# A change to a kernel

A Trainium2 kernel in Tile for eight cores. Each change is traced through the code before it is run; then its result is given, and at the end why.

## The inputs

From the reference program:

~~~python
kernel_name = 'mk_decoder_postln_d1_seqx_r4_aee5e3'
~~~

The reference program's inputs, by name, type and shape, before any split over the cores:

~~~text
x: bfloat16 [8, 256, 256]
ctx_1024: bfloat16 [8, 256, 256]
L0_attn_A_log: bfloat16 [256, 16]
L0_attn_W_B: bfloat16 [16, 256]
L0_attn_W_C: bfloat16 [256, 16]
L0_attn_D_skip: bfloat16 [256]
L0_attn_log_dt: bfloat16 [256]
L0_attn_W_in: bfloat16 [512, 256]
L0_attn_b_in: bfloat16 [512]
L0_attn_W_out: bfloat16 [256, 256]
L0_attn_b_out: bfloat16 [256]
L0_attn_ln_g: bfloat16 [256]
L0_attn_ln_b: bfloat16 [256]
L0_xattn_igate_w: bfloat16 [8, 768]
L0_xattn_igate_b: bfloat16 [8]
L0_xattn_fgate_w: bfloat16 [8, 768]
L0_xattn_fgate_b: bfloat16 [8]
L0_xattn_norm_w: bfloat16 [256]
L0_ffn_gate_w: bfloat16 [6, 256]
L0_ffn_gate_b: bfloat16 [6]
L0_ffn_ew1: bfloat16 [6, 256, 256]
L0_ffn_ew2: bfloat16 [6, 256, 256]
L0_ffn_ew3: bfloat16 [6, 256, 256]
L0_ffn_fc1: bfloat16 [256, 256]
L0_ffn_fc2: bfloat16 [256, 256]
L0_ffn_fc3: bfloat16 [256, 256]
~~~

## The kernel

This version passes the check below.

~~~python
import math
import numpy as np
import concourse.bass as bass
import concourse.tile as tile
from concourse import mybir
BF = mybir.dt.bfloat16
FH = mybir.dt.float16
F32 = mybir.dt.float32
ALU = mybir.AluOpType
AF = mybir.ActivationFunctionType
X = mybir.AxisListType.X
def input_shard_spec():
    b = (("core_a", "core_b", "hbm"), None, None)
    return {"x": b, "ctx_1024": b}
def _consts():
    import ml_dtypes
    p = np.arange(128)
    bf = ml_dtypes.bfloat16
    h16 = np.float16
    cat = lambda *a: np.concatenate([np.ascontiguousarray(x).view(np.uint16) for x in a], 1).view(bf)
    idn = (p[:, None] == p[None, :]).astype(np.float32)
    flip = ((p[:, None] // 32 == p[None, :] // 32) & (p[:, None] % 32 + p[None, :] % 32 == 31)).astype(h16)
    tau = np.concatenate([-8.0 * np.arange(32), -1.0 * np.arange(8)])[None, :].repeat(128, 0)
    dm = np.zeros((128, 4, 16))
    for g in range(4):
        dm[p, g, 4 * g + p // 32] = 1.0
    caus = (np.arange(32)[None, :] + p[:, None] % 32 >= 31).astype(h16)
    one = cat(idn.astype(bf), flip, tau.astype(bf), dm.reshape(128, 64).astype(bf), caus)
    up = (np.arange(256)[None, :] >= p[:, None]).astype(h16)
    neg = np.where(p[None, :] >= p[:, None], 0.0, -30000.0).astype(bf)
    hm = (p[:, None] // 32 == np.arange(4)[None, :]).astype(bf)
    two = cat(idn.astype(h16), -idn.astype(h16), up, neg, (2 * idn).astype(bf), hm)
    s8 = np.zeros((72, 1024))
    s8[64:72] = np.repeat(np.eye(8), 128, axis=1)
    s8[0:8] = -s8[64:72]
    s8[32:40] = -s8[64:72]
    s8 = s8.astype(bf)
    return one, two, s8
def kernel(tc, ins, outs):
    nc = tc.nc
    V, S, P, T = nc.vector, nc.scalar, nc.gpsimd, nc.tensor
    I = {k.replace("L0_", ""): v for k, v in ins.items()}
    scratch = nc.dram_tensor("toep_scratch", [32 + 16 * 256], FH)
    c1, c2, c3 = _consts()
    c1d, c2d, c3d = (nc.inline_tensor(c, f"kconst{i}") for i, c in enumerate((c1, c2, c3)))
    with tc.sbuf_pool(name="cst", bufs=1) as cp, tc.sbuf_pool(name="wrk", bufs=1) as wp, tc.sbuf_pool(
        name="rot", bufs=4
    ) as rp, tc.psum_pool(name="ps", bufs=5) as pp, tc.psum_pool(name="pf", bufs=2) as pf, tc.psum_pool(name="pj", bufs=1) as pj:
        def sb(shape, dt, name):
            return wp.tile(shape, dt, name=name)
        def ps(shape, dt, name):
            return pp.tile(shape, dt, name=name, tag="ps")
        def ps2(shape, dt, name):
            return pf.tile(shape, dt, name=name, tag="pf")
        with tc.manual_schedule():
            body(nc, tc, I, scratch, (c1d, c2d, c3d), cp, sb, rp, ps, ps2, pj, outs[0])
def body(nc, tc, I, scratch, cdram, cp, sb, rp, ps, ps2, pj, out):
    V, S, P, T = nc.vector, nc.scalar, nc.gpsimd, nc.tensor
    Q, A = nc.sync, nc.scalar
    def load(q, name, shape, src, dt=BF):
        t = cp.tile(shape, dt, name=name)
        q.dma_start(out=t[:], in_=src)
        return t
    def load_t(name, src):
        t = cp.tile([128, src.shape[1] // 128, src.shape[0]], BF, name=name)
        Q.dma_start_transpose(out=t[:], in_=src)
        return t
    tokv = lambda a: a[0, :, :].rearrange("(c p) d -> p c d", p=128)
    mat = lambda a: a[:, :].rearrange("(c p) d -> p c d", p=128)
    S.preload_act_table_set("natural_log_exp_and_others")
    alog = load(Q, "alog", [128, 2, 16], I["attn_A_log"][:, :].rearrange("(c p) s -> p c s", p=128))
    ldt = load(Q, "ldt", [128, 2], I["attn_log_dt"][:].rearrange("(c p) -> p c", p=128))
    x_sb = load(Q, "x_sb", [128, 2, 256], tokv(I["x"]))
    cst = load(Q, "cst", [128, 392], cdram[0][:, :])
    vec = cp.tile([5, 256], BF, name="vec")
    for i, n in enumerate(["attn_ln_g", "attn_ln_b", "attn_D_skip"]):
        P.dma_start(out=vec[i : i + 1, :], in_=I[n][:].unsqueeze(0))
    P.dma_start(out=vec[3:5, :], in_=I["attn_b_in"][:].rearrange("(r d) -> r d", r=2))
    winT = load_t("winT", I["attn_W_in"][:, :])
    wb = load(Q, "wb", [16, 256], I["attn_W_B"][:, :])
    cst2 = load(Q, "cst2", [128, 772], cdram[1][:, :])
    zpad = cp.tile([1, 32], FH, name="zpad")
    V.memset(zpad[:], 0.0)
    Q.dma_start(out=scratch[0:32].unsqueeze(0), in_=zpad[:])
    ctx = load(Q, "ctx", [128, 2, 256], tokv(I["ctx_1024"]))
    wc = load(Q, "wc", [128, 2, 16], I["attn_W_C"][:, :].rearrange("(c p) s -> p c s", p=128))
    order = [6, 0, 1, 2, 3, 4, 5]
    wS = [cp.tile([128, 2, 256], BF, name=f"wS{k}") for k in range(3)]
    wE = [cp.tile([128, 2, 1536], BF, name=f"wE{k}") for k in range(3)]
    def wT(e, k, dc, lo, n):
        return wS[k][:, dc, lo : lo + n] if e == 6 else wE[k][:, dc, 256 * e + lo : 256 * e + lo + n]
    idb = cst[:, 0:128]
    flp = cst[:, 128:256].bitcast(FH)
    tau = cst[:, 256:296]
    dmask = cst[:, 296:360].rearrange("p (g s) -> p g s", g=4)
    caus = cst[:, 360:392].bitcast(FH)
    idh = cst2[:, 0:128].bitcast(FH)
    idn = cst2[:, 128:256].bitcast(FH)
    upw = cst2[:, 256:512].bitcast(FH)
    neg = cst2[:, 512:640]
    two = cst2[:, 640:768]
    hmask = cst2[:, 768:772]
    def cpy(e, o, i):
        if e is S:
            S.copy(out=o, in_=i)
        else:
            e.tensor_copy(out=o, in_=i)
    jk = cp.tile([128, 512], BF, name="jk")
    V.memset(jk[:], 0.0)
    def ps3(shape, dt, name):
        return pj.tile(shape, dt, name=name, tag="pj")
    def warm(n):
        jp = ps3([128, 512], F32, "jp")
        for _ in range(n):
            T.matmul(jp[:], jk[:, 0:128], jk[:], start=True, stop=True)
    def ln_rs(mv, name):
        rs = sb([128, 2], F32, name + "_rs")
        S.activation(out=rs[:], in_=mv[:, :, 1], func=AF.Ln, bias=eps5[:])
        S.activation(out=rs[:], in_=rs[:], func=AF.Exp, scale=-0.5)
        return rs
    def ln_stat(mv, c, src, name):
        st = sb([128, 6], F32, f"{name}{c}_st")
        V.bn_stats(out=st[:], in_=src)
        return lambda: V.bn_aggr(out=mv[:, c, :], in_=st[:])
    def ln_stats(mv, srcs, name):
        for f in [ln_stat(mv, c, s, name) for c, s in enumerate(srcs)]:
            f()
    def ln_apply(o, src, mv, rs, c):
        V.tensor_scalar(out=o, in0=src, scalar1=mv[:, c, 0:1], scalar2=rs[:, c : c + 1], op0=ALU.subtract, op1=ALU.mult)
    eps5 = cp.tile([128, 1], F32, name="eps5")
    V.memset(eps5[:], 1e-5)
    ones16 = cp.tile([128, 16], F32, name="ones16")
    V.memset(ones16[:], 1.0 / 256)
    big = cp.tile([72, 256], BF, name="big")
    V.memset(big[:], 3e38)
    lg8 = cp.tile([128, 2, 8], F32, name="lg8")
    V.memset(lg8[:], -1e30)
    lnb = sb([128, 1], F32, "lnb")
    V.memset(lnb[:], 0.5 * math.log(32.0))
    ngs = cp.tile([128, 256], BF, name="ngs")
    V.memset(ngs[:], 0.0)
    V.memset(ngs[64:72, :], 1.0)
    sel = cp.tile([128, 8, 128], BF, name="sel")
    V.memset(sel[64:128], 0.0)
    nm = sb([128, 256], BF, "nm")
    V.memset(nm[:], 0.0)
    xmT = sb([128, 256], FH, "xmT")
    V.memset(xmT[:], 0.0)
    wcT = sb([128, 256], BF, "wcT")
    V.memset(wcT[:], 0.0)
    rt = [cp.tile([128, 4, 128], BF, name=f"rt{k}") for k in range(4)]
    avg = cp.tile([128, 128], BF, name="avg")
    V.memset(avg[:], 1.0 / 128)
    vaug = sb([128, 2, 8, 65], FH, "vaug")
    V.memset(vaug[:, :, :, 32], 1.0)
    onesb = cp.tile([128, 128], BF, name="onesb")
    V.memset(onesb[:], 1.0)
    warm(9)
    mv0 = sb([128, 2, 2], F32, "ln0_mv")
    lac = sb([128, 2, 17], F32, "lac")
    ela = sb([128, 2, 17], F32, "ela")
    earg = sb([128, 2, 16, 40], F32, "earg")
    pta = sb([128, 2, 16, 32], FH, "pta")
    ptb = sb([128, 2, 16, 8], FH, "ptb")
    V.tensor_scalar(out=lac[:, :, 16], in0=ldt[:], scalar1=math.log(1e-4), scalar2=0.0, op0=ALU.max, op1=ALU.min)
    V.scalar_tensor_tensor(out=lac[:, :, 0:16], in0=alog[:], scalar=30.0, in1=lac[:, :, 16:17].to_broadcast([128, 2, 16]), op0=ALU.min, op1=ALU.add)
    S.activation(out=ela[:], in_=lac[:], func=AF.Exp)
    V.tensor_scalar(out=ela[:, :, 0:16], in0=ela[:, :, 0:16], scalar1=-math.log(1e-8), scalar2=1e-8, op0=ALU.min, op1=ALU.max)
    for c in range(2):
        (V, P)[c].tensor_tensor(
            out=earg[:, c],
            in0=ela[:, c, 0:16].unsqueeze(2).to_broadcast([128, 16, 40]),
            in1=tau.unsqueeze(1).to_broadcast([128, 16, 40]),
            op=ALU.mult,
        )
    ln_stats(mv0, [x_sb[:, 0, :], x_sb[:, 1, :]], "ln0")
    S.activation(out=pta[:, 0], in_=earg[:, 0, :, 0:32], func=AF.Exp)
    S.activation(out=ptb[:, 0], in_=earg[:, 0, :, 32:40], func=AF.Exp)
    S.activation(out=pta[:, 1], in_=earg[:, 1, :, 0:32], func=AF.Exp)
    S.activation(out=ptb[:, 1], in_=earg[:, 1, :, 32:40], func=AF.Exp)
    wps = ps([128, 2, 16], BF, "wps")
    for c in range(2):
        T.transpose(wps[:, c, :], wb[:, c * 128 : c * 128 + 128], idb[0:16, 0:16])
    wbT = sb([128, 2, 16], BF, "wbT")
    V.tensor_copy(out=wbT[:], in_=wps[:])
    aps_ = ps([128, 4, 4, 8], F32, "aps")
    for c in range(2):
        for g in range(4):
            T.matmul(aps_[:, g], pta[:, c, 4 * g : 4 * g + 4, :], ptb[:, c, 4 * g : 4 * g + 4, :], start=c == 0 and g == 0, stop=c == 1, skip_group_check=True)
    a_sb = sb([128, 4, 8], FH, "a_sb")
    for s in range(4):
        r = slice(32 * s, 32 * s + 32)
        V.tensor_scalar(out=a_sb[r], in0=aps_[r, :, s, :], scalar1=1.0 / 256, scalar2=None, op0=ALU.mult)
    Q.dma_start(out=bass.AP(scratch, 32, [[8, 128], [1024, 4], [1, 8]]), in_=a_sb[:])
    ctxT = load_t("ctxT", I["ctx_1024"][0, :, :])
    gw = cp.tile([16, 768], BF, name="gw")
    Q.dma_start(out=gw[0:8, :], in_=I["xattn_igate_w"][:, :])
    Q.dma_start(out=gw[8:16, :], in_=I["xattn_fgate_w"][:, :])
    toep = cp.tile([128, 4, 256], FH, name="toep")
    for s in range(4):
        Q.dma_start(out=toep[32 * s : 32 * s + 32], in_=bass.AP(scratch, 256 * s + 1, [[1, 32], [1024, 4], [1, 256]]))
    woutT = load_t("woutT", I["attn_W_out"][:, :])
    wout = load(Q, "wout", [128, 2, 256], mat(I["attn_W_out"]))
    xT = load_t("xT", I["x"][0, :, :])
    mgw = load(Q, "mgw", [6, 256], I["ffn_gate_w"][:, :])
    mgb = load(Q, "mgb", [128, 6], I["ffn_gate_b"][:].partition_broadcast(128))
    for k in range(3):
        Q.dma_start_transpose(out=wS[k][:], in_=I[f"ffn_fc{k + 1}"][:, :])
    for k in range(3):
        Q.dma_start_transpose(out=wE[k][:], in_=I[f"ffn_ew{(1, 3, 2)[k]}"][:, :, :].rearrange("e i d -> (e i) d"))
    vps = ps([128, 2, 6], BF, "vps")
    for c in range(2):
        T.transpose(vps[:, c, 0:5], vec[:, c * 128 : c * 128 + 128], idb[0:5, 0:5])
    vc = sb([128, 2, 5], F32, "vcols")
    V.tensor_copy(out=vc[:], in_=vps[:, :, 0:5])
    LG, LB, DSK, BI0, BI1 = range(5)
    rs0 = ln_rs(mv0, "ln0")
    xh = sb([128, 2, 256], FH, "xh")
    for c in range(2):
        ln_apply(xh[:, c, :], x_sb[:, c, :], mv0, rs0, c)
    dd = sb([128, 2, 128], FH, "dd")
    for c in range(2):
        P.tensor_scalar(out=dd[:, c, :], in0=idh, scalar1=vc[:, c, DSK : DSK + 1], scalar2=None, op0=ALU.mult)
    vec2 = load(P, "vec2", [128, 2], I["attn_b_out"][:].rearrange("(c p) -> p c", p=128))
    xps = ps([128, 2, 256], FH, "xps")
    for c in range(2):
        for dc in range(2):
            T.transpose(xps[:, dc, c * 128 : c * 128 + 128], xh[:, c, dc * 128 : dc * 128 + 128], flp)
    xnT = sb([128, 2, 256], FH, "xnT")
    for dc in range(2):
        V.tensor_scalar(out=xnT[:, dc, :], in0=xps[:, dc, :], scalar1=vc[:, dc, LG : LG + 1], scalar2=vc[:, dc, LB : LB + 1], op0=ALU.mult, op1=ALU.add)
    xpT = sb([128, 2, 256], FH, "xpT")
    zT = sb([128, 2, 256], FH, "zT")
    xpr = sb([128, 2, 8, 4, 32], FH, "xpr")
    def proj(m):
        q = ps([128, 2, 256], F32, f"xz{m}")
        for ec in range(2):
            for dc in range(2):
                T.matmul(q[:, ec, :], winT[:, dc, 256 * m + ec * 128 : 256 * m + ec * 128 + 128], xnT[:, dc, :], start=dc == 0, stop=dc == 1)
        return q
    q = proj(0)
    b = vc[:, :, BI0 : BI0 + 1]
    V.tensor_scalar(out=xpT[:, 0, :], in0=q[:, 0, :], scalar1=b[:, 0], scalar2=None, op0=ALU.add)
    S.activation(out=xpT[:, 1, :], in_=q[:, 1, :], func=AF.Identity, bias=b[:, 1])
    S.preload_act_table_set("silu_and_others")
    for dc in range(2):
        V.tensor_copy(out=xpr[:, dc], in_=xpT[:, dc, :].rearrange("p (j t) -> p j t", j=8).unsqueeze(2).to_broadcast([128, 8, 4, 32]))
    mis = ps([128, 256], BF, "mis")
    for c in range(2):
        T.transpose(mis[0:16, c * 128 : c * 128 + 128], wc[:, c, :], idb)
    gwT = sb([128, 6, 16], BF, "gwT")
    dps = ps([16, 1], F32, "dps")
    for c in range(2):
        T.matmul(dps[:], ones16[:], ela[:, c, 16:17], start=c == 0, stop=c == 1)
    warm(1)
    V.tensor_copy(out=wcT[0:16, :], in_=mis[0:16, 0:256])
    dtm = sb([16, 1], F32, "dtm")
    V.tensor_copy(out=dtm[:], in_=dps[:])
    bps = ps([128, 8, 16], F32, "bps")
    for j in range(8):
        for dc in range(2):
            T.matmul(bps[:, j, :], xpr[:, dc, j], wbT[:, dc, :], start=dc == 0, stop=dc == 1)
    q = proj(1)
    bm = sb([128, 8, 4, 16], FH, "bm")
    for k in range(2):
        js = slice(4 * k, 4 * k + 4)
        V.tensor_tensor(
            out=bm[:, js], in0=bps[:, js, :].unsqueeze(2).to_broadcast([128, 4, 4, 16]),
            in1=dmask.unsqueeze(1).to_broadcast([128, 4, 4, 16]), op=ALU.mult)
    V.tensor_tensor(out=toep[:, :, 0:32], in0=toep[:, :, 0:32], in1=caus.unsqueeze(1).to_broadcast([128, 4, 32]), op=ALU.mult)
    for ec in range(2):
        S.activation(out=zT[:, ec, :], in_=q[:, ec, :], func=AF.Silu, bias=vc[:, ec, BI1 : BI1 + 1])
    S.preload_act_table_set("natural_log_exp_and_others")
    yp = ps([128, 2, 256], F32, "yp")
    for dc in range(2):
        T.matmul(yp[:, dc, :], dd[:, dc, :], xpT[:, dc, :], start=dc == 0, stop=False, skip_group_check=True)
    gwp = ps2([128, 96], BF, "gwp")
    for k in range(6):
        T.transpose(gwp[:, 16 * k : 16 + 16 * k], gw[:, k * 128 : k * 128 + 128], idb[0:16, 0:16])
    V.tensor_copy(out=gwT[:], in_=gwp[:].rearrange("p (k g) -> p k g", k=6))
    gwT2 = sb([128, 2, 16], BF, "gwT2")
    V.tensor_scalar(out=gwT2[:], in0=gwT[:, 0:2, :], scalar1=2.0, scalar2=None, op0=ALU.mult)
    vsum = sb([128, 2, 8], F32, "vsum")
    V.tensor_reduce(out=vsum[:], in_=ctx[:].rearrange("p c (h e) -> p c h e", h=8), axis=X, op=ALU.add)
    V.tensor_scalar(out=vsum[:], in0=vsum[:], scalar1=1.0 / 32, scalar2=None, op0=ALU.mult)
    bout = load(P, "bout", [128, 256], I["attn_b_out"][:].partition_broadcast(128))
    nw = load(P, "nw", [128, 256], I["xattn_norm_w"][:].partition_broadcast(128))
    gbias = cp.tile([128, 16], BF, name="gbias")
    P.dma_start(out=gbias[:, 0:8], in_=I["xattn_igate_b"][:].partition_broadcast(128))
    P.dma_start(out=gbias[:, 8:16], in_=I["xattn_fgate_b"][:].partition_broadcast(128))
    P.dma_start(out=sel[0:72].rearrange("p h t -> p (h t)"), in_=cdram[2][:, :])
    kTm = sb([128, 2, 4, 256], BF, "kTm")
    for dc in range(2):
        P.tensor_tensor(
            out=kTm[:, dc],
            in0=ctxT[:, dc, :].unsqueeze(1).to_broadcast([128, 4, 256]),
            in1=hmask.unsqueeze(2).to_broadcast([128, 4, 256]),
            op=ALU.mult,
        )
    xm = ps([16, 256], F32, "xm")
    for j in range(8):
        w = 256 - 32 * j
        for g in range(4):
            T.matmul(xm[:, 32 * j : 256], bm[:, j, g, :], toep[:, g, 0:w], start=j == 0 and g == 0, stop=j == 7 and g == 3, skip_group_check=True)
    for c in range(2):
        P.tensor_tensor(
            out=vaug[:, c, :, 0:32],
            in0=ctx[:, c, :].rearrange("p (h e) -> p h e", h=8),
            in1=vsum[:, c, :].unsqueeze(2).to_broadcast([128, 8, 32]),
            op=ALU.subtract,
        )
    for c in range(2):
        P.tensor_tensor(out=vaug[:, c, :, 33:65], in0=vaug[:, c, :, 0:32], in1=nw[:].rearrange("p (h e) -> p h e", h=8), op=ALU.mult)
    for k in range(4):
        P.tensor_copy(out=rt[k][0:64], in_=sel[0:64, 4 * (k % 2) : 4 * (k % 2) + 4, :])
        P.memset(rt[k][64:128], 0.0)
    gxp = ps2([128, 5, 16], F32, "gxp")
    gx = sb([128, 2, 16], FH, "gx")
    sw_g = sb([128, 16], F32, "sw_g")
    cg = sb([128, 2, 16], F32, "cg")
    rev = lambda a: a.rearrange("p (c t) -> p c t", c=8)[:, :, ::-1]
    fwd = lambda a: a.rearrange("p (c t) -> p c t", c=8)
    V.tensor_scalar(out=rev(xmT[0:16, :]), in0=fwd(xm[:]), scalar1=dtm[:, 0:1], scalar2=None, op0=ALU.mult)
    for ec in range(2):
        for oc in range(2):
            T.matmul(gxp[:, ec, :], wout[:, oc, ec * 128 : ec * 128 + 128], gwT[:, oc, :], start=oc == 0, stop=oc == 1)
    for oc in range(2):
        T.matmul(gxp[:, 2, :], onesb[:], gwT[:, oc, :], start=oc == 0, stop=oc == 1)
    for c in range(2):
        for k in range(4):
            T.matmul(gxp[:, 3 + c, :], ctxT[:, k % 2, c * 128 : c * 128 + 128], gwT[:, 2 + k, :], start=k == 0, stop=k == 3)
    for dc in range(2):
        T.matmul(yp[:, dc, :], wcT[:, dc * 128 : dc * 128 + 128], xmT[:], start=False, stop=True, skip_group_check=True)
    hp = ps([128, 2, 256], F32, "hp")
    for c in range(2):
        T.matmul(hp[:, c, :], two, x_sb[:, c, :], start=c == 0, stop=False, skip_group_check=True)
        T.matmul(hp[:, c, :], avg[:], bout[:], start=False, stop=False, skip_group_check=True)
    V.tensor_copy(out=gx[:], in_=gxp[:, 0:2, :])
    V.tensor_scalar(out=sw_g[:], in0=gxp[:, 2, :], scalar1=-1.0, scalar2=None, op0=ALU.mult)
    V.tensor_tensor(out=cg[:], in0=gxp[:, 3:5, :], in1=gbias[:].unsqueeze(1).to_broadcast([128, 2, 16]), op=ALU.add)
    yz = sb([128, 2, 256], FH, "yz")
    for dc in range(2):
        V.tensor_tensor(out=rev(yz[:, dc, :]), in0=fwd(yp[:, dc, :]), in1=fwd(zT[:, dc, :]), op=ALU.mult)
    x1h = sb([128, 2, 256], FH, "x1h")
    mv1 = sb([128, 2, 2], F32, "ln1_mv")
    hg = ps([128, 2, 16], F32, "hg")
    for c in range(2):
        for dc in range(2):
            T.matmul(hg[:, c, :], xT[:, dc, c * 128 : c * 128 + 128], gwT2[:, dc, :], start=c == 0 and dc == 0, stop=False, skip_group_check=True)
            T.matmul(hg[:, c, :], vec2[:, dc : dc + 1].to_broadcast([128, 128]), gwT[:, dc, :], start=False, stop=False, skip_group_check=True)
    for dc in range(2):
        for c in range(2):
            T.matmul(hp[:, c, :], yz[:, dc, c * 128 : c * 128 + 128], woutT[:, dc, :], start=False, stop=dc == 1, skip_group_check=True)
    for dc in range(2):
        for c in range(2):
            T.matmul(hg[:, c, :], yz[:, dc, c * 128 : c * 128 + 128], gx[:, dc, :], start=False, stop=dc == 1, skip_group_check=True)
    ln_stats(mv1, [hp[:, 0, :], hp[:, 1, :]], "ln1")
    rs1 = ln_rs(mv1, "ln1")
    warm(4)
    ga = sb([128, 2, 16], F32, "ga")
    gu = sb([128, 2, 16], F32, "gu")
    for c in range(2):
        V.scalar_tensor_tensor(out=gu[:, c, :], in0=sw_g[:], scalar=mv1[:, c, 0:1], in1=hg[:, c, :], op0=ALU.mult, op1=ALU.add)
    for c in range(2):
        V.scalar_tensor_tensor(out=ga[:, c, :], in0=gu[:, c, :], scalar=rs1[:, c : c + 1], in1=cg[:, c, :], op0=ALU.mult, op1=ALU.add)
    fa = sb([128, 2, 8], F32, "fa")
    V.scalar_tensor_tensor(out=fa[:], in0=ga[:, :, 8:16], scalar=-1.0, in1=ga[:, :, 8:16], op0=ALU.mult, op1=ALU.max)
    nb1 = sb([128, 1], F32, "nb1")
    V.scalar_tensor_tensor(out=nb1[:], in0=mv1[:, 1, 0:1], scalar=-1.0, in1=rs1[:, 1:2], op0=ALU.mult, op1=ALU.mult)
    i16 = sb([128, 2, 8], FH, "i16")
    V.tensor_copy(out=i16[:], in_=ga[:, :, 0:8])
    ln_apply(x1h[:, 0, :], hp[:, 0, :], mv1, rs1, 0)
    S.activation(out=fa[:], in_=fa[:], func=AF.Exp, scale=-1.0)
    S.activation(out=fa[:], in_=fa[:], func=AF.Ln, bias=1.0)
    S.activation(out=x1h[:, 1, :], in_=hp[:, 1, :], func=AF.Identity, scale=rs1[:, 1:2], bias=nb1[:])
    lf = sb([128, 2, 8], FH, "lf")
    V.scalar_tensor_tensor(out=lf[:], in0=ga[:, :, 8:16], scalar=0.0, in1=fa[:], op0=ALU.min, op1=ALU.subtract)
    gtps = [ps([72, 256], F32, "gtp0"), ps([8, 256], F32, "gtp1")]
    for gtp in (gtps[0][64:72, :], gtps[1][:]):
        T.matmul(gtp[:, 0:128], i16[:, 0, :], idn, start=True, stop=False, skip_group_check=True)
        T.matmul(gtp[:, 128:256], i16[:, 1, :], idn, start=False, stop=False, skip_group_check=True)
    qT = sb([128, 2, 256], FH, "qT")
    qps = [ps2([128, 256], FH, f"qps{dc}") for dc in range(2)]
    for c in (1, 0):
        for dc in range(2):
            T.transpose(qps[dc][:, c * 128 : c * 128 + 128], x1h[:, c, dc * 128 : dc * 128 + 128], idh)
    for gtp in (gtps[0][64:72, :], gtps[1][:]):
        T.matmul(gtp[:, 0:256], lf[:, 0, :], upw, start=False, stop=False, skip_group_check=True)
        T.matmul(gtp[:, 128:256], lf[:, 1, :], upw[:, 0:128], start=False, stop=True, skip_group_check=True)
    S.copy(out=ngs[0:8, :], in_=gtps[1][:])
    S.copy(out=qT[:, 0, :], in_=qps[0][:])
    S.copy(out=qT[:, 1, :], in_=qps[1][:])
    def scan(k):
        ts = slice(128 * k, 128 * k + 128)
        V.tensor_tensor_scan(out=nm[64:72, ts], data0=gtps[0][64:72, ts], data1=big[64:72, ts], initial=nm[64:72, 127:128] if k else 3e38, op0=ALU.min, op1=ALU.min)
    def blocks(k, es):
        for half, e in enumerate(es):
            e.tensor_tensor(
                out=rt[2 * k + half][64:72], in0=nm[64:72, 128 * k : 128 * k + 128].unsqueeze(1).to_broadcast([8, 4, 128]),
                in1=sel[64:72, 4 * half : 4 * half + 4, :], op=ALU.mult)
    def low(k):
        ts = slice(128 * k, 128 * k + 128)
        V.tensor_tensor(out=ngs[32:40, ts], in0=gtps[1][:, ts], in1=ngs[0:8, ts], op=ALU.subtract)
    scan(0)
    low(0)
    blocks(0, (V, V))
    scan(1)
    low(1)
    blocks(1, (V, P))
    UN = [(0, 0, 0), (4, 0, 0), (0, 0, 1), (0, 1, 1), (4, 0, 1), (4, 1, 1)]
    kps, dps_, Cs = {}, {}, {}
    def pre(u, pool=None):
        h0, jc, tc_ = UN[u]
        kp = kps[u] = (pool or ps)([128, 4, 128], F32, f"kp{u}")
        for i in range(4):
            h = h0 + i
            T.matmul(kp[:, i, :], kTm[:, h // 4, h % 4, jc * 128 : jc * 128 + 128], qT[:, h // 4, tc_ * 128 : tc_ * 128 + 128], start=True, stop=True)
    def mask(u):
        h0, jc, tc_ = UN[u]
        dps_[u] = ps([128, 4, 128], F32, f"dp{u}")
        if jc == tc_:
            T.matmul(dps_[u][:], idb, neg.unsqueeze(1).to_broadcast([128, 4, 128]), start=True, stop=False, skip_group_check=True)
    def main(u):
        h0, jc, tc_ = UN[u]
        T.matmul(dps_[u][:], ngs[:, jc * 128 : jc * 128 + 128], rt[2 * tc_ + h0 // 4][:], start=jc != tc_, stop=True, skip_group_check=True)
    def fin(u, e=V):
        D = rp.tile([128, 4, 128], FH, name="D", tag="D")
        S.activation(out=D[:], in_=dps_[u][:], func=AF.Exp)
        C = Cs[u] = sb([128, 4, 128], FH, f"C{u}")
        e.tensor_tensor(out=C[:], in0=kps[u][:], in1=D[:], op=ALU.mult)
    def evac(u):
        k = sb([128, 4, 128], F32, f"ks{u}")
        S.copy(out=k[:], in_=kps[u][:])
        kps[u] = k
    fq = ps3([128, 2, 8], F32, "fq")
    T.matmul(fq[:, 0, :], upw[:, 0:128], lf[:, 0, :], start=True, stop=True)
    T.matmul(fq[:, 1, :], upw[:, 0:128], lf[:, 1, :], start=True, stop=False)
    T.matmul(fq[:, 1, :], upw[:, 128:256], lf[:, 0, :], start=False, stop=True)
    fcum = sb([128, 2, 8], F32, "fcum")
    S.copy(out=fcum[:], in_=fq[:])
    mask(0)
    mask(1)
    pre(0)
    warm(1)
    main(0)
    pre(1, ps2)
    main(1)
    fin(0)
    mnp = ps2([128, 2, 128], BF, "mnp")
    for c in range(2):
        T.transpose(mnp[:, c, :], nm[:, c * 128 : c * 128 + 128], idb)
    nfl = sb([128, 2, 8], F32, "nfl")
    V.tensor_tensor(out=nfl[:], in0=mnp[:, :, 64:72], in1=fcum[:], op=ALU.subtract)
    pre(2)
    mask(2)
    main(2)
    fin(1)
    pre(3)
    mask(3)
    main(3)
    fin(2)
    S.activation(out=nfl[:], in_=nfl[:], func=AF.Exp, bias=lnb[:])
    eps_n = 1e-6 * math.sqrt(32.0)
    x2h = sb([128, 2, 256], FH, "x2h")
    mv2 = sb([128, 2, 2], F32, "ln2_mv")
    rs2 = sb([128, 2], F32, "ln2_rs")
    hT, na, co_, hw_ = {}, {}, {}, {}
    def hmm(c, half, pool):
        H = hT[c, half] = pool([128, 4, 65], F32, f"hT{c}{half}")
        for i in range(4):
            h = half * 4 + i
            if c == 0:
                T.matmul(H[:, i, :], Cs[half][:, i, :], vaug[:, 0, h, :], start=True, stop=True)
            else:
                T.matmul(H[:, i, :], Cs[2 + 2 * half][:, i, :], vaug[:, 0, h, :], start=True, stop=False)
                T.matmul(H[:, i, :], Cs[3 + 2 * half][:, i, :], vaug[:, 1, h, :], start=False, stop=True)
    def n1(c, half):
        if half == 0:
            na[c] = sb([128, 8], F32, f"na{c}"), sb([128, 8, 32], F32, f"sq{c}"), sb([128, 8], F32, f"ssq{c}")
        a, sq, ssq = na[c]
        H = hT[c, half]
        hs = slice(4 * half, 4 * half + 4)
        S.activation(out=sq[:, hs, :], in_=H[:, :, 0:32], func=AF.Square)
    def n1b(c, half):
        a, sq, ssq = na[c]
        H = hT[c, half]
        hs = slice(4 * half, 4 * half + 4)
        V.tensor_tensor(out=a[:, hs], in0=H[:, :, 32], in1=nfl[:, c, hs], op=ALU.max)
        V.scalar_tensor_tensor(out=a[:, hs], in0=H[:, :, 32], scalar=-1.0, in1=a[:, hs], op0=ALU.mult, op1=ALU.max)
    def n1c(c, half):
        a, sq, ssq = na[c]
        hs = slice(4 * half, 4 * half + 4)
        V.tensor_reduce(out=ssq[:, hs], in_=sq[:, hs, :], axis=X, op=ALU.add)
    def n2a(c):
        a, sq, ssq = na[c]
        P.tensor_scalar(out=a[:], in0=a[:], scalar1=eps_n, scalar2=None, op0=ALU.add)
        P.tensor_tensor(out=a[:], in0=a[:], in1=a[:], op=ALU.mult)
    def n2b(c, part=None):
        a, sq, ssq = na[c]
        if part != 1:
            co_[c] = sb([128, 8], F32, f"co{c}")
            V.scalar_tensor_tensor(out=co_[c][:], in0=a[:], scalar=32e-5, in1=ssq[:], op0=ALU.mult, op1=ALU.add)
            if part == 0:
                return
        co = co_[c]
        S.activation(out=co[:], in_=co[:], func=AF.Ln, scale=1.0 / 32)
        S.activation(out=co[:], in_=co[:], func=AF.Exp, scale=-0.5)
    def n3a(c):
        hw = hw_[c] = sb([128, 8, 32], F32, f"hw{c}")
        for half in range(2):
            hs = slice(4 * half, 4 * half + 4)
            V.tensor_tensor(out=hw[:, hs, :], in0=hT[c, half][:, :, 33:65], in1=co_[c][:, hs].unsqueeze(2).to_broadcast([128, 4, 32]), op=ALU.mult)
    def n3b(c):
        hw = hw_[c]
        V.tensor_tensor(out=hw[:], in0=hw[:], in1=x1h[:, c, :].rearrange("p (h e) -> p h e", h=8), op=ALU.add)
    def n3c(c):
        return ln_stat(mv2, c, hw_[c][:].rearrange("p h e -> p (h e)"), "ln2")
    def n4a(c):
        S.activation(out=rs2[:, c : c + 1], in_=mv2[:, c, 1:2], func=AF.Ln, bias=eps5[:])
        S.activation(out=rs2[:, c : c + 1], in_=rs2[:, c : c + 1], func=AF.Exp, scale=-0.5)
    def n4b(c):
        ln_apply(x2h[:, c, :], hw_[c][:].rearrange("p h e -> p (h e)"), mv2, rs2, c)
    x2T = sb([128, 2, 2, 128], FH, "x2T")
    ge = sb([128, 2, 6], BF, "ge")
    gbc = sb([128, 2, 6, 128], BF, "gbc")
    sg = sb([128, 2, 6], F32, "sg")
    sr = sb([128, 2, 6], F32, "sr")
    st = sb([128, 2, 6], F32, "st")
    top = sb([128, 2, 8], F32, "top")
    mk = sb([128, 2, 6], F32, "mk")
    sw = sb([128, 2], F32, "sw")
    lps_ = {}
    def x2t(c, e):
        xp = ps3([128, 2, 128], FH, f"x2p{c}")
        for dc in range(2):
            T.transpose(xp[:, dc, :], x2h[:, c, dc * 128 : dc * 128 + 128], idh)
        cpy(e, x2T[:, c], xp[:])
    def logits(c):
        lps = ps2([128, 6], F32, f"lps{c}")
        for dc in range(2):
            T.matmul(lps[:], x2T[:, c, dc, :], mgT[:, dc, :], start=dc == 0, stop=dc == 1)
        V.tensor_tensor(out=lg8[:, c, 0:6], in0=lps[:], in1=mgb[:], op=ALU.add)
    def router1(c):
        l = lg8[:, c, 0:6]
        if c == 0:
            V.tensor_scalar(out=sg[:, c], in0=l, scalar1=-80.0, scalar2=-1.0, op0=ALU.max, op1=ALU.mult)
            S.activation(out=sg[:, c], in_=sg[:, c], func=AF.Exp)
            V.max(out=top[:, c, :], in_=lg8[:, c, :])
            V.tensor_scalar(out=mk[:, c], in0=l, scalar1=top[:, c, 1:2], scalar2=None, op0=ALU.is_ge)
        else:
            S.activation(out=st[:, c], in_=l, func=AF.Tanh, scale=0.5)
            S.activation(out=sg[:, c], in_=l, func=AF.Silu)
            V.max(out=top[:, c, :], in_=lg8[:, c, :])
            V.tensor_scalar(out=sr[:, c], in0=l, scalar1=-1.0, scalar2=None, op0=ALU.min)
            V.tensor_scalar(out=mk[:, c], in0=l, scalar1=top[:, c, 1:2], scalar2=None, op0=ALU.is_ge)
            V.reciprocal(out=sr[:, c], in_=sr[:, c])
    def router1b(c):
        if c == 0:
            V.tensor_scalar(out=sg[:, c], in0=sg[:, c], scalar1=1.0, scalar2=None, op0=ALU.add)
            yield
            V.reciprocal(out=sg[:, c], in_=sg[:, c])
        else:
            V.tensor_scalar(out=st[:, c], in0=st[:, c], scalar1=0.5, scalar2=0.5, op0=ALU.mult, op1=ALU.add)
            V.tensor_tensor(out=sg[:, c], in0=sg[:, c], in1=sr[:, c], op=ALU.mult)
            yield
            V.tensor_tensor(out=sg[:, c], in0=sg[:, c], in1=st[:, c], op=ALU.max)
        yield
        V.tensor_tensor(out=mk[:, c], in0=mk[:, c], in1=sg[:, c], op=ALU.mult)
        yield
        V.tensor_reduce(out=sw[:, c : c + 1], in_=mk[:, c], axis=X, op=ALU.add)
        yield
        V.tensor_scalar(out=sw[:, c : c + 1], in0=sw[:, c : c + 1], scalar1=1e-8, scalar2=None, op0=ALU.add)
        yield
        V.reciprocal(out=sw[:, c : c + 1], in_=sw[:, c : c + 1])
        yield
        V.tensor_scalar(out=ge[:, c], in0=mk[:, c], scalar1=sw[:, c : c + 1], scalar2=None, op0=ALU.mult)
    gbp = {}
    def router2m(c):
        for k in range(2):
            es = range(4 * k, min(4 * k + 4, 6))
            gb = gbp[c, k] = (ps2, ps3)[k]([128, len(es), 128], F32, f"gb{c}{k}")
            for i, e in enumerate(es):
                T.matmul(gb[:, i, :], ge[:, c, e : e + 1].to_broadcast([128, 128]), idb, start=i == 0, stop=i == len(es) - 1, skip_group_check=True)
    def router2e(c):
        for k in range(2):
            S.copy(out=gbc[:, c, 4 * k : 4 + 2 * k, :], in_=gbp[c, k][:])
    yo, hh, hms = {}, {}, {}
    def up(c, n):
        e = order[n]
        h = hh[c, n] = ps([128, 2, 2, 128], F32, f"h_{c}_{e}")
        for k in range(2):
            for ic in range(2):
                for dc in range(2):
                    T.matmul(h[:, k, ic, :], wT(e, k, dc, ic * 128, 128), x2T[:, c, dc, :], start=dc == 0, stop=dc == 1)
    gated = {}
    def act_a(c, n):
        e = order[n]
        sl = rp.tile([128, 2, 128], BF, name="sl", tag="sl")
        S.activation(out=sl[:], in_=hh[c, n][:, 0], func=AF.Silu)
        if e < 6:
            sg_ = rp.tile([128, 2, 128], BF, name="sg_", tag="sg_")
            (P if n % 3 == 2 else V).tensor_tensor(out=sg_[:], in0=sl[:], in1=gbc[:, c, e, :].unsqueeze(1).to_broadcast([128, 2, 128]), op=ALU.mult)
            sl = sg_
        h3 = rp.tile([128, 2, 128], BF, name="h3", tag="h3")
        S.copy(out=h3[:], in_=hh[c, n][:, 1])
        gated[c, n] = sl, h3
    def act_b(c, n):
        hm = hms[c, n] = rp.tile([128, 2, 128], BF, name="hm", tag="hm")
        V.tensor_tensor(out=hm[:], in0=gated[c, n][0][:], in1=gated[c, n][1][:], op=ALU.mult)
    def down(c, n):
        e = order[n]
        if n == 0:
            yo[c] = ps2([128, 256], F32, f"yo{c}")
            T.matmul(yo[c][:], idh, x2h[:, c, :], start=True, stop=False)
        for ic in range(2):
            T.matmul(yo[c][:], hms[c, n][:, ic, :], wT(e, 2, ic, 0, 256), start=False, stop=n == 6 and ic == 1)
    o_sb = [sb([128, 256], BF, f"o_sb{c}") for c in range(2)]
    mv3 = sb([128, 2, 2], F32, "ln3_mv")
    rs3 = sb([128, 2], F32, "ln3_rs")
    I32 = mybir.dt.int32
    def newton(var, name):
        nv, ny, nt = (sb([128, 1], F32, name + k) for k in "vyt")
        V.tensor_scalar(out=nv[:], in0=var, scalar1=1e-5, scalar2=None, op0=ALU.add)
        yield ny
        V.tensor_scalar(out=nt[:].bitcast(I32), in0=nv[:].bitcast(I32), scalar1=1, scalar2=None, op0=ALU.arith_shift_right)
        yield
        V.tensor_scalar(out=ny[:].bitcast(I32), in0=nt[:].bitcast(I32), scalar1=-1, scalar2=0x5F3759DF, op0=ALU.mult, op1=ALU.add)
        for _ in range(2):
            yield
            V.scalar_tensor_tensor(out=nt[:], in0=ny[:], scalar=nv[:], in1=ny[:], op0=ALU.mult, op1=ALU.mult)
            yield
            V.tensor_scalar(out=nt[:], in0=nt[:], scalar1=-0.5, scalar2=1.5, op0=ALU.mult, op1=ALU.add)
            yield
            V.tensor_tensor(out=ny[:], in0=ny[:], in1=nt[:], op=ALU.mult)
    def out_(c):
        ln_stat(mv3, c, yo[c][:], "ln3")()
        S.preload_act_table_set("natural_log_exp_and_others")
        S.activation(out=rs3[:, c : c + 1], in_=mv3[:, c, 1:2], func=AF.Ln, bias=eps5[:])
        S.activation(out=rs3[:, c : c + 1], in_=rs3[:, c : c + 1], func=AF.Exp, scale=-0.5)
        ln_apply(o_sb[c][:], yo[c][:], mv3, rs3, c)
    def step(g, n=1):
        for _ in range(n):
            next(g, None)
    hmm(0, 0, ps2)
    n1(0, 0)
    n1b(0, 0)
    pre(4)
    mask(4)
    main(4)
    hmm(0, 1, ps2)
    fin(3)
    n1(0, 1)
    n1c(0, 0)
    n1b(0, 1)
    pre(5)
    mask(5)
    main(5)
    n2a(0)
    fin(4)
    n1c(0, 1)
    warm(2)
    n2b(0, 0)
    hmm(1, 0, ps)
    fin(5)
    n2b(0, 1)
    n3a(0)
    n1(1, 0)
    n3b(0)
    n1b(1, 0)
    f = n3c(0)
    n1c(1, 0)
    f()
    warm(2)
    hmm(1, 1, ps)
    mps = ps2([128, 2, 6], BF, "mps")
    for c in range(2):
        T.transpose(mps[:, c, :], mgw[:, c * 128 : c * 128 + 128], idb[0:6, 0:6])
    mgT = sb([128, 2, 6], BF, "mgT")
    warm(4)
    n1(1, 1)
    n4a(0)
    S.copy(out=mgT[:], in_=mps[:])
    n1b(1, 1)
    n4b(0)
    n1c(1, 1)
    n2a(1)
    n2b(1)
    x2t(0, V)
    logits(0)
    router1(0)
    S.preload_act_table_set("silu_and_others")
    r0 = router1b(0)
    up(0, 0)
    n3a(1)
    step(r0)
    n3b(1)
    step(r0)
    f = n3c(1)
    step(r0)
    f()
    step(r0)
    nw1 = newton(mv2[:, 1, 1:2], "nw1")
    y1 = next(nw1)
    step(r0)
    step(nw1)
    step(r0)
    step(nw1)
    step(r0)
    step(nw1)
    up(0, 1)
    act_a(0, 0)
    up(0, 2)
    warm(5)
    step(nw1, 2)
    router2m(0)
    router2e(0)
    up(0, 3)
    act_b(0, 0)
    step(nw1, 20)
    V.tensor_scalar(out=x2h[:, 1, :], in0=hw_[1][:].rearrange("p h e -> p (h e)"), scalar1=mv2[:, 1, 0:1], scalar2=y1[:], op0=ALU.subtract, op1=ALU.mult)
    act_a(0, 1)
    up(0, 4)
    up(0, 5)
    x2t(1, S)
    act_a(0, 2)
    act_b(0, 1)
    logits(1)
    router1(1)
    bg = [router1b(1)]
    def back(m):
        for _ in range(m):
            for g in list(bg):
                if next(g, 0) == 0:
                    bg.remove(g)
    every = cp.tile([128, 2, 8, 256], BF, name="every")
    def send(cc, c):
        cc.remote_dma_broadcast_einops(every[:, c], o_sb[c][:], remote_sem=cc.sems[c], repeat="R p f -> S p R f")
    def store(cc, c):
        cc.wait_inc(cc.sems[c], 16, acquire=[every[:, c]])
        Q.dma_start(out=out[:, 128 * c : 128 * c + 128, :].rearrange("r p d -> p r d"), in_=every[:, c])
    with tc.collective(replica_groups=[list(range(8))], shared_outs=[every[:, c] for c in range(2)], sems=2) as cc:
        seq = [(c, n) for c in range(2) for n in range(7)]
        down(0, 0)
        for k, (c, n) in enumerate(seq):
            if 0 < k < 12:
                act_a(*seq[k + 2])
            back(1)
            if k == 5:
                router2e(1)
            if 0 < k < 13:
                act_b(*seq[k + 1])
            if k > 0:
                back(2 if k > 6 else 1)
            if 1 < k < 10:
                up(*seq[k + 4])
            if k:
                down(c, n)
            if k == 3:
                back(9)
                router2m(1)
            if k == 6:
                ln_stat(mv3, 0, yo[0][:], "ln3")()
                g = newton(mv3[:, 0, 1:2], "nw3")
                y3 = next(g)
                bg.append(g)
            if k == 9:
                back(9)
                nb3 = sb([128, 1], F32, "nb3")
                V.scalar_tensor_tensor(out=nb3[:], in0=mv3[:, 0, 0:1], scalar=-1.0, in1=y3[:], op0=ALU.mult, op1=ALU.mult)
            if k == 11:
                S.activation(out=o_sb[0][:], in_=yo[0][:], func=AF.Identity, scale=y3[:], bias=nb3[:])
        send(cc, 0)
        out_(1)
        send(cc, 1)
        store(cc, 0)
        store(cc, 1)
    return
~~~

## The check

Each version is built for the chip and then run in the instruction-level simulator with its race detector on. The run must end, and the outputs must be finite and agree with the reference within bounds. A version can fail by a data race, a semaphore race, a deadlock, NaN or inf, wrong values, a read of memory that it has not written, or a refusal by the build. The simulator fills memory that was never written with NaN and refuses most reads of bytes that still belong to an earlier tile. Tile gives a tile its slot at its first write; tiles of one tag take their slots in the order in which the code first writes them, while other ready work may be reordered; a deadlock over slots is found when the kernel is built.

## Change 1, to the kernel above

~~~diff
--- before.py
+++ after.py
@@ -221,11 +221,13 @@
     dd = sb([128, 2, 128], FH, "dd")
     for c in range(2):
         P.tensor_scalar(out=dd[:, c, :], in0=idh, scalar1=vc[:, c, DSK : DSK + 1], scalar2=None, op0=ALU.mult)
+    warm(2)
     vec2 = load(P, "vec2", [128, 2], I["attn_b_out"][:].rearrange("(c p) -> p c", p=128))
     xps = ps([128, 2, 256], FH, "xps")
     for c in range(2):
         for dc in range(2):
             T.transpose(xps[:, dc, c * 128 : c * 128 + 128], xh[:, c, dc * 128 : dc * 128 + 128], flp)
+    warm(1)
     xnT = sb([128, 2, 256], FH, "xnT")
     for dc in range(2):
         V.tensor_scalar(out=xnT[:, dc, :], in0=xps[:, dc, :], scalar1=vc[:, dc, LG : LG + 1], scalar2=vc[:, dc, LB : LB + 1], op0=ALU.mult, op1=ALU.add)
@@ -252,7 +254,7 @@
     dps = ps([16, 1], F32, "dps")
     for c in range(2):
         T.matmul(dps[:], ones16[:], ela[:, c, 16:17], start=c == 0, stop=c == 1)
-    warm(1)
+    warm(2)
     V.tensor_copy(out=wcT[0:16, :], in_=mis[0:16, 0:256])
     dtm = sb([16, 1], F32, "dtm")
     V.tensor_copy(out=dtm[:], in_=dps[:])
@@ -356,7 +358,7 @@
             T.matmul(hg[:, c, :], yz[:, dc, c * 128 : c * 128 + 128], gx[:, dc, :], start=False, stop=dc == 1, skip_group_check=True)
     ln_stats(mv1, [hp[:, 0, :], hp[:, 1, :]], "ln1")
     rs1 = ln_rs(mv1, "ln1")
-    warm(4)
+    warm(6)
     ga = sb([128, 2, 16], F32, "ga")
     gu = sb([128, 2, 16], F32, "gu")
     for c in range(2):
@@ -372,7 +374,6 @@
     ln_apply(x1h[:, 0, :], hp[:, 0, :], mv1, rs1, 0)
     S.activation(out=fa[:], in_=fa[:], func=AF.Exp, scale=-1.0)
     S.activation(out=fa[:], in_=fa[:], func=AF.Ln, bias=1.0)
-    S.activation(out=x1h[:, 1, :], in_=hp[:, 1, :], func=AF.Identity, scale=rs1[:, 1:2], bias=nb1[:])
     lf = sb([128, 2, 8], FH, "lf")
     V.scalar_tensor_tensor(out=lf[:], in0=ga[:, :, 8:16], scalar=0.0, in1=fa[:], op0=ALU.min, op1=ALU.subtract)
     gtps = [ps([72, 256], F32, "gtp0"), ps([8, 256], F32, "gtp1")]
@@ -380,14 +381,15 @@
         T.matmul(gtp[:, 0:128], i16[:, 0, :], idn, start=True, stop=False, skip_group_check=True)
         T.matmul(gtp[:, 128:256], i16[:, 1, :], idn, start=False, stop=False, skip_group_check=True)
     qT = sb([128, 2, 256], FH, "qT")
+    for gtp in (gtps[0][64:72, :], gtps[1][:]):
+        T.matmul(gtp[:, 0:256], lf[:, 0, :], upw, start=False, stop=False, skip_group_check=True)
+        T.matmul(gtp[:, 128:256], lf[:, 1, :], upw[:, 0:128], start=False, stop=True, skip_group_check=True)
     qps = [ps2([128, 256], FH, f"qps{dc}") for dc in range(2)]
     for c in (1, 0):
         for dc in range(2):
             T.transpose(qps[dc][:, c * 128 : c * 128 + 128], x1h[:, c, dc * 128 : dc * 128 + 128], idh)
-    for gtp in (gtps[0][64:72, :], gtps[1][:]):
-        T.matmul(gtp[:, 0:256], lf[:, 0, :], upw, start=False, stop=False, skip_group_check=True)
-        T.matmul(gtp[:, 128:256], lf[:, 1, :], upw[:, 0:128], start=False, stop=True, skip_group_check=True)
     S.copy(out=ngs[0:8, :], in_=gtps[1][:])
+    S.activation(out=x1h[:, 1, :], in_=hp[:, 1, :], func=AF.Identity, scale=rs1[:, 1:2], bias=nb1[:])
     S.copy(out=qT[:, 0, :], in_=qps[0][:])
     S.copy(out=qT[:, 1, :], in_=qps[1][:])
     def scan(k):
~~~

### Trace

1. The diff, hunk by hunk.
 - `warm(2)` after the `dd` loop and `warm(1)` after the `xps` transposes: new `jp` tiles, tag `pj`, one bank.
 - `warm(1)` becomes `warm(2)` after `dps`, and `warm(4)` becomes `warm(6)` after `rs1`: more matmuls into the same kind of tile.
 - The activation that writes `x1h[:, 1, :]` from `hp[:, 1, :]` leaves its place after the `AF.Ln` on `fa`.
 - The four `upw` matmuls into `gtps` move ahead of the `qps` transposes.
 - The activation returns after `S.copy(out=ngs[0:8, :], in_=gtps[1][:])`, which is below those transposes.

2. Added warms: does a new `jp` disturb a live tile of `pj`? Before `fq`, the only tiles of that tag are `jp` tiles, and nothing reads them. Operands are `jk`, set by `V.memset(jk[:], 0.0)`, as BF `[128,128]` and `[128,512]`. The output is 512 fp32, which is 2048 bytes, one bank. Each matmul has `start=True`, so nothing accumulates on stale data. The next `jp` waits only for earlier matmuls on the same engine. `warm(1)` after the transposes writes `pj` while `xps` lies in `ps`, a different bank. Closed.

3. Moved `upw` matmuls: are their operands ready? `lf` is written by `V.scalar_tensor_tensor(out=lf[:], ...)` above, and `upw` comes from `cst2`. Each `gtp` opens with `i16` times `idn` over columns 0:128 with `start=True`, then 128:256 with `start=False`. The Trainium skill's PSUM page says that a first matmul with the flag clears the bits of the whole bank and later ones overwrite clear columns and add to set ones. So columns 128:256 overwrite once, then `lf[:, 0, :]` adds over 0:256 and `lf[:, 1, :]` adds over 128:256. The transposes that used to stand between went to `qps` in `pf`, other banks. The sum is unchanged.

4. `hp` slot: does a later last reader of `hp` block the tag `ps`? Around here `hp`, `gtp0` and `gtp1` hold three of five slots, and the next new `ps` tile, `dp0`, is first written far below. The moved activation needs `rs1` and `nb1`, both written earlier, and stands on the scalar queue behind the `ngs` copy, which needs only `gtps[1]`. No wait runs backwards. No deadlock appears.

5. Who writes `x1h[:, 1, :]` before its first read? The writers of `x1h` in the whole body are `ln_apply(x1h[:, 0, :], hp[:, 0, :], mv1, rs1, 0)` and the moved `S.activation(out=x1h[:, 1, :], ...)`. No memset covers the tile. The loop `for c in (1, 0)` runs by hand as follows.
 - c=1, dc=0: reads `x1h[:, 1, 0:128]` into `qps[0][:, 128:256]`.
 - c=1, dc=1: reads `x1h[:, 1, 128:256]` into `qps[1][:, 128:256]`.
 - c=0, dc=0 and 1: read `x1h[:, 0, ...]`, which is written.
 In the new text the activation follows all four.

6. Could the dependency tracking still place the activation first? Dependencies follow the order in which instructions are traced. The c=1 transposes find no earlier writer of those bytes, so they take no wait on the scalar engine. The later activation gets a write-after-read dependency on the transposes. The order read, then write, is therefore enforced rather than left to chance, so this is not a race. `tc.manual_schedule()` gives no sign of reversing it.

7. What do the bytes hold? `x1h` is `sb([128, 2, 256], FH, "x1h")` in `wrk` with its own name and thus its own tag, so no earlier tile's values fill columns 256:512 of each partition. 256 elements of 2 bytes, 512 bytes per partition, are read unwritten. They hold the simulator's NaN fill.

8. Where would it go? `qps` goes to `qT[:, 0, :]` and `qT[:, 1, :]`, whose columns 128:256 feed `kp2` to `kp5` where `tc_` is 1, then `C`, then `hT[1, ...]` and the output of the second token block. The later `x1h[:, 1, :]` write reaches only `n3b(1)`, too late for `qT`. The damage is not overwritten.

9. Weighing: the warms, the reordered `gtps` sums and the slot of `hp` all hold. The first fault met is certain on every schedule: the transposes with c=1 read half of `x1h` before anything writes it. A NaN in the output would be its consequence; the read itself comes first. The forecast is a failure as a read of memory never written.

Verdict before the run: it reads memory that it has not written, or goes out of bounds (chance of passing: 2 in 100).

### Result

The version produced NaN or inf.

~~~text
concourse.bass_interp.WorkerFailure: Worker process crashed during simulation: 1 (exit code 1), 2 (exit code 1), 3 (exit code 1), 4 (exit code 1), 5 (exit code 1), 6 (exit code 1), 7 (exit code 1), 8 (exit code 1)
Worker 1 raised bass_rust.NonfiniteError: qps0_509 has 16384 nan elements, 50%
(The other workers' errors are in this exception's `raised`, and on stderr.)
~~~

## Trying a fix

Step 5 found this fault. `qps0_509` is `qps[0]`, 128 by 256 elements; its 16384 NaN elements, 50%, are the 128 by 128 block that the c=1, dc=0 transpose fills from unwritten `x1h[:, 1, 0:128]`. The transposes must follow the moved activation.

~~~diff
--- before.py
+++ after.py
@@ -385,10 +385,10 @@
         T.matmul(gtp[:, 0:256], lf[:, 0, :], upw, start=False, stop=False, skip_group_check=True)
         T.matmul(gtp[:, 128:256], lf[:, 1, :], upw[:, 0:128], start=False, stop=True, skip_group_check=True)
+    S.copy(out=ngs[0:8, :], in_=gtps[1][:])
+    S.activation(out=x1h[:, 1, :], in_=hp[:, 1, :], func=AF.Identity, scale=rs1[:, 1:2], bias=nb1[:])
     qps = [ps2([128, 256], FH, f"qps{dc}") for dc in range(2)]
     for c in (1, 0):
         for dc in range(2):
             T.transpose(qps[dc][:, c * 128 : c * 128 + 128], x1h[:, c, dc * 128 : dc * 128 + 128], idh)
-    S.copy(out=ngs[0:8, :], in_=gtps[1][:])
-    S.activation(out=x1h[:, 1, :], in_=hp[:, 1, :], func=AF.Identity, scale=rs1[:, 1:2], bias=nb1[:])
     S.copy(out=qT[:, 0, :], in_=qps[0][:])
     S.copy(out=qT[:, 1, :], in_=qps[1][:])
~~~

Both halves of `x1h` are now written before the four transposes, which wait for the activation. The chain `lf`, `gtps`, `ngs` copy, activation, transposes, `qT` copies runs one way, so no cycle arises. The `ngs` copy stays ahead of the activation and the added warms stay. Tile counts and space are unchanged: `qps` still takes the two `pf` slots after `gwp` and `gxp`. A hidden second fault is unlikely. Chance of passing: 96 in 100.

The patched version passed the check.

The pass confirms that the read of `x1h[:, 1, :]` now follows its write; the patched version was not run on a chip. The patch cures the fault and takes back no line of the change. It brings one more order: through the scalar queue, the c=1 transposes also come behind the `ngs` copy. Moving the activation alone above them would do for this fault, but would lose its place behind that copy. No run tested the added `warm` calls alone.

## Why change 1 failed

The rule that decides the case is Tile's, and step 6 applies it: dependencies follow trace order, so a later writer gives an earlier reader nothing to wait for. Before the change, the activation stood above the transposes, and that place alone made them wait for it; no memset covers the tile.

On a chip there is no NaN fill, so the transposes would take whatever SBUF bytes lay there and `qT` columns 128:256 would be wrong: real harm, not run.

The trace in hindsight. The forecast was right about the cause, though the check reported it as NaN in `qps0`. Step 5 decided it, by listing the writers of `x1h` against the four transposes. Step 6 correctly ruled out a race, and step 7 correctly named the NaN fill. One claim is false: step 9, "The forecast is a failure as a read of memory never written", which the verdict repeats; the check raised no error on the read and stopped at the transposes' result, `qps0_509`. The failing run says nothing of what lies beyond that point, but the patched version keeps the added `warm` calls and the `gtps` reorder, keeps the activation behind the `ngs` copy, and passes, which agrees with steps 2 to 4.

To carry over. When a change moves the only writer of part of a tile, check that every reader of that part still stands below it in the code, since Tile orders by trace and a late writer does not delay an earlier reader.
